# Adaptive layer-norm block with attention, projection and gated feed-forward

A Trainium2 kernel in raw Bass, and a series of changes to it. Each change is traced through the code, then its result is given.

For each of two batches, five engine programs run side by side, and semaphores wrapped as `Tally` order them, with `past(k)` asking for k + 1 increments. `scores` fills one of three PSUM slots, `maximum` and `exponent` turn it into half a tile of the eight-deep ring `e_v`, and `attend` follows `LAG` tiles later, summing one head into `acc`, which spans two PSUM banks. When a head ends, the vector and scalar engines copy `acc` into `ost` and raise `took_low` and `took_high`; `split_head` on the pool engine and `store_head` on the sync queue then send it to DRAM. Within a batch, the next head's first `attend` waits on both semaphores before it overwrites `acc`. After attention, a loop over 32 token tiles runs the projection, the gated feed-forward and the residual sum, and reuses the PSUM regions.

## The inputs

The reference program's inputs, by name, type and shape:

~~~text
L0_attn_x: float32 [2, 2048, 256]
L0_attn_query_proj: float32 [16, 16, 256]
L0_attn_key_proj: float32 [16, 16, 256]
L0_attn_value_proj: float32 [16, 64, 256]
L0_attn_output_proj: float32 [256, 16, 64]
L0_ffn_w_gate: float32 [704, 256]
L0_ffn_w_up: float32 [704, 256]
L0_ffn_w_down: float32 [256, 704]
L0_c: float32 [2, 256]
L0_wmod: float32 [256, 1536]
~~~

## The kernel

This version passes the check below. Parts that the changes do not touch are left out, as marked.

~~~python
import concourse.bass as bass
from concourse import mybir
from contextlib import ExitStack
F32 = mybir.dt.float32
F16 = mybir.dt.float16
BF16 = mybir.dt.bfloat16
I32 = mybir.dt.int32
F32R = mybir.dt.float32r
ALU = mybir.AluOpType
ACT = mybir.ActivationFunctionType
AX = mybir.AxisListType
B, N, D, H, VD, F = 2, 2048, 256, 16, 64, 704
HV = H * VD
P = 128
NT = N // P
EPS = 1e-5
BELOW_ONE = 1.0 - 2.0 ** -24
SNAP = 1.5 * 2.0 ** 22
EXPONENT = 0x7F800000
SQUARE = (2.0 ** 23 / 12.0) ** 0.5
FLOOR = 5461.0 * 1024.0
LEAST = 1e-30
GROUP = 4
NG = NT // GROUP
JT = H * NT
JG = JT // GROUP
UNITS = 2 * JT
LAG = 7
ERING = 8
EARLY = 9
FCH = 6
TILES = B * NT
QUADS = TILES // GROUP
V_AT, E_AT = 98272, 163808
WV_AT, WO_AT, OST_AT, VP_AT, WGU_AT, WQ_AT, WK_AT = 90080, 81888, 73696, 67552, 56288, 54240, 52192
HI_AT, ST_AT = 48096, 35808
class Tally:
    def __init__(self, sem, step=1):
        self.sem, self.step = sem, step
    def past(self, k):
        return self.sem, self.step * (k + 1)
class Own:
    def __init__(self, sem):
        self.sem, self.n = sem, 0
    def next(self):
        self.n += 1
        return self.sem, self.n
# ... lines 48 to 64 left out
def adaln_block(nc, x, cT, wmod, wq, wk, wv, wo, wgu, wd, out):
    ctx = ExitStack()
    with ctx:
        def sb(name, shape, dt=F32):
            return ctx.enter_context(nc.sbuf_tensor(name, shape, dt))
        def place(name, shape, at, dt=F32):
            return nc.alloc_sbuf_tensor_at(name, shape, dt, offset=at)
        def tally(name, step=1):
            return Tally(ctx.enter_context(nc.semaphore(name)), step)
        def own(name):
            return Own(ctx.enter_context(nc.semaphore(name)))
        pe, act, dve, pool, sp = nc.tensor, nc.scalar, nc.vector, nc.gpsimd, nc.sync
        qk_d = nc.dram_tensor("qk_parts", [B, 2, 2, 256, N], F16).ap()
        o_d = nc.dram_tensor("o_heads", [B, 2, HV, N], F32).ap()
        rows_d = nc.dram_tensor("mod_rows", [4, B, D], F32).ap()
# ... lines 80 to 126 left out
        slot = [ctx.enter_context(nc.psum_tensor(f"slot{i}", [P, 1024], F32)) for i in range(3)]
        acc = ctx.enter_context(nc.psum_tensor("acc", [P, 1024], F32))
        quarter = [slot[2][:, 0:512], slot[2][:, 512:1024], acc[:, 0:512], acc[:, 512:1024]]
        def region(tensor, at, *shape):
            size = 1
            for s in shape:
                size *= s
            v = tensor[:, at:at + size]
            if len(shape) == 2:
                return v.rearrange("p (a b) -> p a b", b=shape[1])
            if len(shape) == 3:
                return v.rearrange("p (a b c) -> p a b c", b=shape[1], c=shape[2])
            return v
        def blocks(ap):
            return ap.rearrange("p (a b) -> p a b", b=16)
        def wide(ap, nb):
            return ap.unsqueeze(2).to_broadcast([P, nb, 16])
        wgu_r = region(v_sb, 13568, 11, D)
        wd_r = [region(v_sb, 10752, F), region(v_sb, 10752 + F, F)]
        w_xn = place("w_xn", [P, 1408], OST_AT)
        w_big = vp[:, :, :, :, :].rearrange("p a b c d -> p (a b c d)")[:, 0:1408]
        wm = region(v_sb, 4480, 2, 1536)
# ... lines 149 to 194 left out
        def down_at(i):
            return acc[:, 512:512 + D] if i + 1 < TILES else acc[:, 0:D]
        def mix_range(i):
            return 0 if 0 <= i - 3 < TILES else F, F + D if 0 <= i - 1 < TILES else F
# ... lines 199 to 227 left out
        var2_made, hid_mul, out_made = tally("var2_made"), tally("hid_mul"), tally("out_made")
        mix_normal, mix_added, mix_snapped = tally("mix_normal"), tally("mix_added"), tally("mix_snapped")
        xq_low, hq_low = tally("xq_low"), tally("hq_low")
        dve_own = own("dve_own")
        mod_mm, rows_mm, tok_turned, qk_mm = tally("mod_mm"), tally("rows_mm"), tally("tok_turned"), tally("qk_mm")
        v_mm, gu_turn, dn_turn, scored = tally("v_mm"), tally("gu_turn"), tally("dn_turn"), tally("scored")
        half_attended = tally("half_attended")
        attended, bound_mm, proj_mm, x_turned = tally("attended"), tally("bound_mm"), tally("proj_mm"), tally("x_turned")
        gate_mm, up_mm, h_turned, down_mm = tally("gate_mm"), tally("up_mm"), tally("h_turned"), tally("down_mm")
        rstd2_made = tally("rstd2_made")
        uses, last_uses = bank_uses()
        def values_copied(b, i, c):
            if i < EARLY:
                return v_act.past(b * (NT + EARLY) + 2 * i + c)
            return v_dve.past(b * (NT - EARLY) + i - EARLY) if c else v_act.past(b * (NT + EARLY) + EARLY + i)
# ... lines 243 to 254 left out
        def quarter_of(b, kind, n):
            return quarter[uses[b][kind, n][0]]
        def normalised(b, g):
            return xn_made.past(b * NG + g)
        def load_x(b, g):
            sp.dma_start(x_v[:, g * GROUP:(g + 1) * GROUP, :],
                         x_t[b][:, g * GROUP:(g + 1) * GROUP, :]).then_inc(got_x[g].sem, 16)
        def load_qk_weights():
            sp.dma_start(wq_s[:, :, :], wq.rearrange("(k p) n -> p k n", p=P)).then_inc(got_qkw.sem, 16)
            sp.dma_start(wk_s[:, :, :], wk.rearrange("(k p) n -> p k n", p=P)).then_inc(got_qkw.sem, 16)
        def load_stack(b, h):
            s = h % 2
            if h >= 2:
                sp.wait_ge(*scored.past(b * UNITS + 2 * ((h - 2) * NT + NT - 1) + 1))
            rows = slice(h * 16, h * 16 + 16)
            q, k = qk_d[b, 0, :, rows, :], qk_d[b, 1, :, rows, :]
            odd = q.rearrange("a r (f c n) -> c a r f n", c=2, n=512)
            for c in range(2):
                for t in range(2):
                    at = c * 64 + t * 32
                    sp.dma_start(stq[at:at + 32, s, :].rearrange("p (f n) -> p f n", n=512),
                                 odd[c]).then_inc(stack_in[s].sem, 16)
                    sp.dma_start(stk[at:at + 32, s, :], k[t:t + 1].to_broadcast([2, 16, N])).then_inc(stack_in[s].sem, 16)
        def store_head(b, h):
            sp.wait_ge(*head_split.past(4 * (b * H + h) + 3))
            for part, src in enumerate((ost_hi[:, :].bitcast(F32), ost[:, :])):
                for half in range(2):
                    sp.dma_start(o_d[b, part, h * VD:(h + 1) * VD, half * 1024:(half + 1) * 1024],
                                 src[half * VD:(half + 1) * VD, :]).then_inc(o_out.sem, 16)
        def load_heads(u):
            b, r = divmod(u, NT // 2)
            if u >= 2:
                sp.wait_ge(*proj_mm.past(2 * u - 3))
            sp.wait_ge(*o_out.past(b * H + H - 1))
            for part in range(2):
                sp.dma_start(o_r[:, u % 2, part].bitcast(F32),
                             o_d[b, part, :, r * 256:(r + 1) * 256].rearrange("(c p) n -> p c n", p=P)).then_inc(o_in[u % 2].sem, 16)
        def load_tokens(q):
            b, r = divmod(q, NG)
            if q >= 2:
                sp.wait_ge(*x2_made.past(GROUP * q - GROUP - 1))
            sp.dma_start(xi_r[q % 2], x_t[b][:, r * GROUP:(r + 1) * GROUP, :]).then_inc(x_in[q % 2].sem, 16)
# ... lines 297 to 366 left out
        def products(o, pairs):
            for n, (xl, xh, wl, wh) in enumerate(pairs):
                for m, (a, w) in enumerate(((xh, wh), (xh, wl), (xl, wh))):
                    mm = pe.matmul(o, a, w, start=(n == 0 and m == 0), stop=(n == len(pairs) - 1 and m == 2))
            return mm
        def idle_turns(o, n):
            for _ in range(n):
                pe.transpose(o[:, 0:P], ident[:, :], ident[:, :])
        def turn_tokens(b, g):
# ... lines 376 to 379 left out
            elif b:
                pe.wait_ge(*exped.past(b * UNITS - 1))
            elif g == 1:
                pe.wait_ge(*ratio_made.past(0))
            if b == 0 and g == 0:
                pe.wait_ge(*made_ident.past(1))
            for k in range(2):
                for i in range(GROUP):
                    mm = pe.transpose(z[:, k * 512 + i * P:k * 512 + (i + 1) * P],
                                      xn_r[:, g, i, k * P:(k + 1) * P], ident[:, :])
            mm.then_inc(tok_turned.sem)
        def take_quarter(b, kind, n):
            q, before = uses[b][kind, n]
            if before:
                pe.wait_ge(*quarter_read(before))
            elif b == 0 and q < 2:
                pe.wait_ge(*mod_cols.past(0))
            elif b and q < 2:
                pe.wait_ge(*exped.past(b * UNITS - 1))
            elif b:
                pe.wait_ge(*took_high.past(b * H - 1))
            return quarter[q]
        def bounds():
            pe.wait_ge(*wsq_made.past(0))
            pe.wait_ge(*most_made.past(0))
            for o in range(2):
                for r in range(2):
                    at = 4 * o + 2 * r
                    for k in range(2):
                        mm = pe.matmul(slot[1][:, at:at + 2], wsq[o][:, k, r * P:(r + 1) * P], most[:, 0, k, :],
                                       start=(k == 0), stop=(k == 1))
            mm.then_inc(bound_mm.sem)
        def queries_keys(b, g, r):
            w_lo, w_hi = (wq_lo, wq_hi) if r < 2 else (wk_lo, wk_hi)
            rows = r % 2
            o = take_quarter(b, "qk", (b * NG + g) * 4 + r)
            products(o, [(w_lo[:, k, rows * P:(rows + 1) * P], w_hi[:, k, rows * P:(rows + 1) * P],
                          hT_lo[g][:, k, :], hT_hi[g][:, k, :]) for k in range(2)]).then_inc(qk_mm.sem)
        def values(b, i, c):
            g, m = divmod(i, GROUP)
            o = take_quarter(b, "v", 2 * (b * NT + i) + c)
            products(o, [(hT_lo[g][:, k, m * P:(m + 1) * P], hT_hi[g][:, k, m * P:(m + 1) * P],
                          wv_lo[:, k, c * 512:(c + 1) * 512], wv_hi[:, k, c * 512:(c + 1) * 512])
                         for k in range(2)]).then_inc(v_mm.sem)
        def mod_rows_pe():
            pe.wait_ge(*got_mod2.past(0))
            pe.wait_ge(*lines_made.past(0))
            o = take_quarter(0, "rows", 0)
            for k in range(2):
                for t, v in enumerate(row_order):
                    mm = pe.matmul(o[32 * t:32 * t + 32, 0:D], lines[:, k].rearrange("p a b -> p (a b)"),
                                   wm[:, k, 512 + v * D:512 + (v + 1) * D], start=(k == 0), stop=(k == 1))
            mm.then_inc(rows_mm.sem)
        def turn_gate_up():
            pe.wait_ge(*gu_quant.past(1))
            for n in range(6):
                k, lo = n // 3, n % 3 * 4
                o = take_quarter(0, "gu", n)
                for j in range(min(4, 11 - lo)):
                    mm = pe.transpose(o[:, j * P:(j + 1) * P], wgu_r[:, lo + j, k * P:(k + 1) * P], ident[:, :])
                mm.then_inc(gu_turn.sem)
        def turn_down():
            pe.wait_ge(*dn_quant.past(1))
            for n in range(4):
                dt, lo, m = n // 2, (0, 4)[n % 2], (4, 2)[n % 2]
                o = take_quarter(1, "dn", n)
                for j in range(m):
                    w = min(P, F - (lo + j) * P)
                    mm = pe.transpose(o[0:w, j * P:(j + 1) * P],
                                      wd_r[dt][:, (lo + j) * P:(lo + j) * P + w], ident[:, :])
                mm.then_inc(dn_turn.sem)
        def prepare_pe(b):
            if b == 0:
# ... lines 453 to 474 left out
            else:
                turn_gate_up()
        def scores(b, j, half):
            h, i = divmod(j, NT)
            u = 2 * j + half
            s = u % 3
            if half == 0 and i == 0:
                pe.wait_ge(*stack_in[h % 2].past(b * (H // 2) + h // 2))
            if u >= 3:
                pe.wait_ge(*exped.past(b * UNITS + u - 3))
            elif s < 2:
                pe.wait_ge(*tok_out.past(b * NG + 2 + s))
            else:
                for q in range(2):
                    pe.wait_ge(*quarter_read(last_uses[b][q]))
            for c in range(2):
                for side in range(2):
                    mm = pe.matmul(slot[s][side * VD:(side + 1) * VD, c * 512:(c + 1) * 512],
                                   stk[c * 64:c * 64 + 64, h % 2, i * P + side * VD:i * P + (side + 1) * VD],
                                   stq[c * 64:c * 64 + 64, h % 2, half * 512:half * 512 + 512], start=True, stop=True)
            mm.then_inc(scored.sem)
        def attend(b, n):
            pair, step = divmod(n, 4)
            j = 2 * pair + step % 2
            last = step >= 2
            h, i = divmod(j, NT)
            g, gi = divmod(j, GROUP)
            if step == 0 and gi == 0:
                pe.wait_ge(*vp_made.past(b * JG + g))
            if step == 0 and i == 0 and h:
                pe.wait_ge(*took_low.past(b * H + h - 1))
                pe.wait_ge(*took_high.past(b * H + h - 1))
            elif step == 0 and i == 0:
                for q in range(2, 4):
                    pe.wait_ge(*quarter_read(last_uses[b][q]))
            if step == 2:
                pe.wait_ge(*half_attended.past(b * JT // 2 + pair))
            for side in range(2):
                c = (pair + last + side) % 2
                rows = slice(side * 64, side * 64 + 64)
                for half in range(2):
                    n0 = half * 1024 + c * 512
                    mm = pe.matmul(acc[half * VD:(half + 1) * VD, c * 512:(c + 1) * 512], vp[rows, g % 3, gi, half, :],
                                   e_v[rows, j % ERING, n0:n0 + 512], start=(i == 0 and not last),
                                   stop=(i == NT - 1 and last))
            if step == 1:
                mm.then_inc(half_attended.sem)
            if last:
                mm.then_inc(attended.sem)
        def project(i):
            u, r = divmod(i, 2)
            b = i // NT
            if r == 0:
                pe.wait_ge(*o_in[u % 2].past(u // 2))
            if i % NT == 0:
                pe.wait_ge(*wo_split.past(8 * b + 7))
            if i < 3:
                pe.wait_ge(*exped.past(B * UNITS - 1))
            elif i == 3:
                pe.wait_ge(*took_high.past(B * H - 1))
            else:
                pe.wait_ge(*x2_made.past(i - 1))
            products(proj[i], [(o_r[:, u % 2, 1, c, r * P:(r + 1) * P], o_r[:, u % 2, 0, c, r * P:(r + 1) * P],
                                wo_lo[b][:, c, :], wo_hi[b][:, c, :]) for c in range(8)]).then_inc(proj_mm.sem)
        def turn_x(i):
            pe.wait_ge(*in_scaled.past(i))
            if i:
                pe.wait_ge(*xq_low.past(i - 1))
            else:
                pe.wait_ge(*took_high.past(B * H - 1))
            for k in range(2):
                mm = pe.transpose(acc[:, 768 + k * P:768 + (k + 1) * P],
                                  mix_q[:, (i + 1) % 2, F + k * P:F + (k + 1) * P], ident[:, :])
            mm.then_inc(x_turned.sem)
        def down(i):
            b = i // NT
            pe.wait_ge(*hq_low.past(i))
            if i % NT == 0:
                pe.wait_ge(*wdb_low.past(b))
            if i == TILES - 1:
                pe.wait_ge(*x2_made.past(TILES - 1))
            elif i:
                pe.wait_ge(*out_made.past(i - 1))
            products(down_at(i), [(hqT_lo[:, i % 2, c, :], hqT_hi[i % 2][:, c // 2, c % 2 * P:(c % 2 + 1) * P], wdb_lo[b][:, c, :],
                                            wdb_hi[b][:, c, :]) for c in range(FCH)]).then_inc(down_mm.sem)
        def turn_h(i):
            pe.wait_ge(*hid_scaled.past(i))
# ... lines 562 to 565 left out
            for c in range(FCH):
                mm = pe.transpose(tp[:, c * P:(c + 1) * P], mix_q[:, (i + 3) % 2, c * P:(c + 1) * P], ident[:, :])
            mm.then_inc(h_turned.sem)
        def gate_up(i):
            pe.wait_ge(*xq_low.past(i))
# ... lines 571 to 576 left out
            for w in range(2):
                for c in range(2):
                    n0 = w * F + c * 352
                    mm = products(gu[w][:, c * 512:c * 512 + 352],
                                  [(xqT_lo[:, i % 2, k, :], xqT_hi[:, i % 2, k, :], wgu_lo[:, k, n0:n0 + 352],
                                    wgu_hi[k][:, n0:n0 + 352]) for k in range(2)])
                mm.then_inc((up_mm if w else gate_mm).sem)
        def tensor_program():
            pe.wait_ge(*made_ident.past(1))
            idle_turns(acc, 26)
            pe.wait_ge(*got_mod.past(0))
            pe.wait_ge(*c_silu.past(0))
            for j in range(4):
                for k in range(2):
                    mm = pe.matmul(slot[2][:, 2 * j:2 * j + 2], wm[:, k, j * P:(j + 1) * P], sc4[:, 1, k, :],
                                   start=(k == 0), stop=(k == 1))
            mm.then_inc(mod_mm.sem)
            idle_turns(acc, 6)
            for b in range(B):
                prepare_pe(b)
                for j in range(JT + LAG):
                    if j == JT + 3 and b == B - 1:
                        project(0)
                        project(1)
                    jv = j - LAG
                    ends = jv % NT == NT - 1
                    for half in range(2):
                        if j < JT:
                            scores(b, j, half)
                        if jv >= 0 and not ends:
                            attend(b, 2 * jv + half)
                        if jv >= 0 and ends and half == 0:
                            attend(b, 2 * jv)
                            attend(b, 2 * jv + 1)
                    if j < NT - EARLY:
                        for c in range(2):
                            values(b, EARLY + j, c)
                    if b + 1 < B and j in (JT + 3, JT + 5):
                        turn_tokens(b + 1, (j - JT) // 2 - 1)
            project(2)
            for i in range(2, TILES + 4):
# ... lines 618 to 629 left out
                if i >= 4:
                    down(i - 4)
        def high(dst, src):
            return act.copy(dst, src)
        def take_tokens(b, g):
            z = slot[g % 2]
            act.wait_ge(*tok_turned.past(b * NG + g))
            if b == 0 and g == 0:
                act.wait_ge(*mod_cols.past(0))
            if b and g < 2:
                act.wait_ge(*attended.past(b * JT - 6 + g))
            for dst in (hT[g], hT_hi[g]):
                for k in range(2):
                    ins = act.activation(dst[:, k, :], z[:, k * 512:(k + 1) * 512], ACT.Identity,
                                         bias=sa[:, k, b:b + 1], scale=a1[:, k, b:b + 1])
            ins.then_inc(tok_out.sem)
        def part_act(b, g, r):
# ... lines 647 to 652 left out
            act.activation(part_r[g % 2][:, r, 0, :], quarter_of(b, "qk", n), ACT.Copy,
                           scale=even[:, r // 2, r % 2, b:b + 1]).then_inc(part_high.sem)
        def take_values_act(b, i):
            if i == 0:
                act.wait_ge(*normalised(b, NG - 1))
            if b == 0 and i == 4:
                act.wait_ge(*rows_mm.past(0))
            if b == 0 and i == 10:
                act.wait_ge(*rows_made.past(0))
            if b == 0 and i == 12:
                act.wait_ge(*rows_out.past(0))
            for c in range(2 if i < EARLY else 1):
                n = 2 * (b * NT + i) + c
                act.wait_ge(*v_mm.past(n))
                act.copy(v_sb[:, i * HV + c * 512:i * HV + (c + 1) * 512], quarter_of(b, "v", n)).then_inc(v_act.sem)
        def prepare_act(b):
            if b == 0:
                act.wait_ge(*got_qkw.past(0))
                high(wq_hi[:, :, :], wq_s[:, :, :])
                high(wk_hi[:, :, :], wk_s[:, :, :]).then_inc(wqk_high.sem)
                act.activation(wsq[0], wq_s[:, :, :], ACT.Square)
                act.activation(wsq[1], wk_s[:, :, :], ACT.Square).then_inc(wsq_made.sem)
                take_tokens(0, 0)
            else:
                act.wait_ge(*attended.past(b * JT - 1))
            for g in range(NG):
                for r in range(4):
# ... lines 680 to 684 left out
                if b == 0 and g == 0:
                    act.wait_ge(*got_wv.past(0))
                    high(wv_hi[:, :, :], wv_s[:, :, :]).then_inc(wv_high.sem)
            for i in range(EARLY):
                take_values_act(b, i)
            if b == 0:
                for n in range(6):
                    k, lo = n // 3, n % 3 * 4
                    m = min(4, 11 - lo)
                    act.wait_ge(*gu_turn.past(n))
                    act.copy(wguT[:, k, lo * P:(lo + m) * P], quarter_of(b, "gu", n)[:, 0:m * P]).then_inc(gu_turned.sem)
            else:
                for n in range(4):
# ... lines 698 to 700 left out
                    for j, r, c in ((0, P, 4),) if lo == 0 else ((0, P, 1), (1, VD, 1)):
                        act.copy(wdT[0:r, lo + j:lo + j + c, dt * P:(dt + 1) * P],
                                 o[0:r, j * P:(j + c) * P].rearrange("p (a b) -> p a b", b=P)).then_inc(dn_turned.sem)
        def exponent(b, j, half):
            g, i = divmod(j, GROUP)
            u = 2 * j + half
            act.wait_ge(*maxed.past(b * UNITS + u))
            if half == 0 and j >= ERING:
                act.wait_ge(*attended.past(b * JT + j - ERING))
            act.activation(e_v[:, j % ERING, half * 1024:(half + 1) * 1024], slot[u % 3][:, :], ACT.Exp,
                           bias=nm[:, g % 4, i, half:half + 1], accum_out=ssum[:, g % 4, i, half:half + 1]).then_inc(exped.sem)
        def attend_act(b):
            act.wait_ge(*v_mm.past(2 * (b * NT + EARLY) - 1))
            for p in range(2):
                for r in range(4):
                    act.wait_ge(*part_out[p][r].past(b * NG // 2 + 1))
            for j in range(JT + LAG):
                jv = j - LAG
                if j == ERING - 2:
                    act.wait_ge(*v_mm.past(2 * (b * NT + 3 * GROUP) - 1))
                if j == ERING - 1:
                    act.wait_ge(*v_mm.past(2 * (b * NT + NT) - 1))
                if b + 1 < B and j in (JT + 4, JT + 6):
                    take_tokens(b + 1, (j - JT) // 2 - 2)
                for half in range(2):
                    if half == 0 and jv >= 0 and jv % NT == NT - 1:
                        h = jv // NT
                        act.wait_ge(*attended.past(b * JT + jv))
                        if b * H + h >= 1:
                            act.wait_ge(*o_out.past(b * H + h - 1))
                        act.copy(ost[:, 512:1024], acc[:, 512:1024])
                        act.wait_ge(*took_low.past(b * H + h))
                        act.copy(ost[:, 256:512], acc[:, 256:512]).then_inc(took_high.sem)
                    if half == 0 and j % GROUP == 0 and GROUP <= j <= JT:
                        g = j // GROUP - 1
                        act.wait_ge(*diff_made.past(b * JG + g))
                        act.activation(cor[:, g % 4], dlt[:, g % 4], ACT.Exp).then_inc(cor_made.sem)
                    if j < JT:
                        exponent(b, j, half)
                    if half == 0 and j < NT - EARLY:
                        take_values_act(b, EARLY + j)
                if j == JT + 2 and b == B - 1:
                    act.wait_ge(*vp_made.past(B * JG - 1))
                    for k in range(2):
                        high(wgu_hi[k][:, :], wguT[:, k, :]).then_inc(wgu_high.sem)
                    stretch(0)
                    square(1)
                    stretch(1)
        def split_down_act(b):
            act.wait_ge(*wd_folded.past(b * FCH + FCH - 1))
            high(wdb_hi[b][:, :, :], wdb[b][:, :, :]).then_inc(wdb_high.sem)
        def square(i):
            lo, hi = mix_range(i)
            act.wait_ge(*mix_normal.past(i - 1))
            act.activation(mix_sq[:, lo:hi], mix_n[:, lo:hi], ACT.Square, scale=SQUARE).then_inc(mix_squared.sem)
        def stretch(i):
            act.wait_ge(*rstd2_made.past(i))
            if i:
                act.wait_ge(*input_made.past(i - 1))
            act.activation(zx, x2_r[:, i % 7, :], ACT.Identity, bias=shift[:, i % 2:i % 2 + 1],
                           scale=rstd[:, i % 2, 0:1]).then_inc(zx_made.sem)
        def take_x(i):
            act.wait_ge(*x_turned.past(i))
            if i >= 2:
                act.wait_ge(*up_mm.past(i - 2))
            high(xqT_hi[:, i % 2].rearrange("p a b -> p (a b)"), acc[:, 768:1024]).then_inc(xq_high.sem)
        def take_h(i):
            act.wait_ge(*h_turned.past(i))
            if i >= 2:
                act.wait_ge(*down_mm.past(i - 2))
            high(hqT_hi[i % 2], tp[:, 0:768].rearrange("p (a b) -> p a b", b=D)).then_inc(hq_high.sem)
        def silu(i):
            act.wait_ge(*gate_mm.past(i))
            if i >= 2:
                act.wait_ge(*hid_mul.past(i - 2))
            act.activation(sg[:, i % 2, :].rearrange("p (a b) -> p a b", b=352),
                           gu[0][:, :].rearrange("p (a b) -> p a b", b=512)[:, :, 0:352], ACT.Silu).then_inc(silu_made.sem)
        def scalar_program():
            act.dma_start(sc4[:, 0], cT).then_inc(got_c.sem, 16)
            act.dma_start(wm[:, :, 0:512], wm_d[:, :, 0:512]).then_inc(got_mod.sem, 16)
            act.wait_ge(*got_c.past(0))
            act.activation(sc4[:, 1], sc4[:, 0], ACT.Exp, scale=-1.0).then_inc(c_exp.sem)
            for b in range(B):
                prepare_act(b)
                attend_act(b)
            act.wait_ge(*attended.past(B * JT - 1))
            for i in range(2, TILES + 4):
                if i <= TILES + 1:
# ... lines 789 to 792 left out
                    take_h(i - 4)
                if i <= TILES + 2:
                    square(i)
                if i <= TILES + 1:
                    silu(i - 2)
                if i == 2:
                    split_down_act(0)
                if i == NT:
                    split_down_act(1)
        def low(eng, dst, full, hi):
            return eng.tensor_tensor(dst, full, hi.bitcast(F32), ALU.subtract)
        def settle(ins):
            sem, n = dve_own.next()
            ins.then_inc(sem)
            dve.wait_ge(sem, n)
        def stats(b, g):
            dve.wait_ge(*got_x[g].past(b))
            for i in range(GROUP):
                ins = dve.bn_stats(st6[:, g, i, :], x_v[:, g * GROUP + i, :])
            settle(ins)
            for i in range(GROUP):
                ins = dve.bn_aggr(mv[:, g, i, :], st6[:, g, i, :])
            settle(ins)
            dve.tensor_scalar(ve[:, g, :], mv[:, g, :, 1], EPS, None, ALU.add).then_inc(var_made.sem)
        def normalise(b, g):
            dve.wait_ge(*rstd_made.past(b * NG + g))
            if b:
                dve.wait_ge(*attended.past(b * JT - 8 + g // 2))
            for i in range(GROUP):
                ins = dve.tensor_scalar(xn_r[:, g, i, :], x_v[:, g * GROUP + i, :], mv[:, g, i, 0:1],
                                        rstd[:, g, i:i + 1], ALU.subtract, ALU.mult)
            ins.then_inc(xn_made.sem)
        def low_tokens(b, g):
            dve.wait_ge(*tok_out.past(b * NG + g))
            low(dve, hT_lo[g][:, :, :], hT[g], hT_hi[g][:, :, :]).then_inc(tok_low.sem)
        def weight_step(b, n):
            part, s = divmod(n, 9)
# ... lines 830 to 835 left out
            if n == 0 and b == 1:
                dve.wait_ge(*got_wd.past(0))
                dve.wait_ge(*o_out.past(H - 1))
            if s == 0:
                ins = dve.tensor_reduce(amax, blocks(src), AX.X, ALU.max, apply_absolute_value=True)
# ... lines 841 to 854 left out
            else:
                dve.tensor_tensor(blocks(src), blocks(xn), wide(scale, nb), ALU.mult).then_inc((dn_quant if b else gu_quant).sem)
                return
            settle(ins)
# ... lines 859 to 865 left out
            dve.scalar_tensor_tensor(size, sign, -1.0, src, ALU.add, ALU.mult).then_inc(rows_read.sem)
            dve.wait_ge(*rows_read.past(0))
            settle(dve.tensor_scalar(size, size, 0.25, None, ALU.max))
            dve.scalar_tensor_tensor(gate, sign, -1.0, size, ALU.add, ALU.mult).then_inc(rows_made.sem)
        def level():
            dve.wait_ge(*bound_mm.past(0))
            settle(dve.tensor_scalar(bound[:, :, :, :], slot[1][:, 0:8].rearrange("p (o r b) -> p o r b", r=2, b=B),
                                     LEAST, None, ALU.max))
            settle(dve.reciprocal(even[:, 1], bound[:, 1]))
            dve.tensor_tensor(bound[:, 0], bound[:, 0], even[:, 1], ALU.mult).then_inc(ratio_made.sem)
            dve.wait_ge(*root_made.past(0))
            settle(dve.tensor_scalar(bound[:, 0].bitcast(I32), bound[:, 1].bitcast(I32), EXPONENT, None, ALU.bitwise_and))
            dve.reciprocal(even[:, 1], bound[:, 0])
            dve.tensor_scalar(even[:, 0], bound[:, 0], 0.25, None, ALU.mult).then_inc(even_made.sem)
            dve.wait_ge(*even_made.past(0))
        def part_dve(b, g, r):
            n = (b * NG + g) * 4 + r
            dve.wait_ge(*part_high.past(n))
            dve.scalar_tensor_tensor(part_r[g % 2][:, r, 1, :], quarter_of(b, "qk", n), even[:, r // 2, r % 2, b:b + 1],
                                     part_r[g % 2][:, r, 0, :], ALU.mult, ALU.subtract).then_inc(part_low.sem)
        def take_values_dve(b, i):
            tile = b * NT + i
            dve.wait_ge(*v_mm.past(2 * tile + 1))
            if b == 0 and i == 12:
                dve.wait_ge(*rows_out.past(0))
            if b == 0 and i == 13:
                dve.wait_ge(*gu_turn.past(5))
            if b and i == 10:
                dve.wait_ge(*dn_turn.past(3))
            dve.tensor_copy(v_sb[:, i * HV + 512:(i + 1) * HV], quarter_of(b, "v", 2 * tile + 1)).then_inc(v_dve.sem)
        def prepare_dve(b):
            if b == 0:
                dve.wait_ge(*wqk_high.past(0))
                dve.wait_ge(*wsq_made.past(0))
                low(dve, wq_lo[:, :, :], wq_s[:, :, :], wq_hi[:, :, :])
                low(dve, wk_lo[:, :, :], wk_s[:, :, :], wk_hi[:, :, :]).then_inc(wqk_low.sem)
                stats(0, 1)
                low_tokens(0, 0)
# ... lines 904 to 921 left out
            for s in range(step, 18):
                if b == 0 and s == 13:
                    mod_rows_dve()
                weight_step(b, s)
        def maximum(b, j, half):
            g, i = divmod(j, GROUP)
            u = 2 * j + half
            dve.wait_ge(*scored.past(b * UNITS + u))
            dve.tensor_reduce(nm[:, g % 4, i, half:half + 1], slot[u % 3][:, :], AX.X, ALU.max, negate=True).then_inc(maxed.sem)
        def attend_dve(b):
            for j in range(JT + LAG):
                jv = j - LAG
                for half in range(2):
                    if j < JT:
                        maximum(b, j, half)
                    if half == 0 and jv >= 0 and jv % NT == NT - 1:
                        h = jv // NT
                        dve.wait_ge(*attended.past(b * JT + jv))
                        if b * H + h >= 1:
                            dve.wait_ge(*o_out.past(b * H + h - 1))
                        dve.tensor_copy(ost[:, 0:256], acc[:, 0:256]).then_inc(took_low.sem)
                if j < NT - EARLY:
                    take_values_dve(b, EARLY + j)
                if j == JT + 2 and b + 1 < B:
                    stats(b + 1, 0)
                    stats(b + 1, 1)
                    normalise(b + 1, 0)
                    normalise(b + 1, 1)
                    stats(b + 1, 2)
                    low_tokens(b + 1, 0)
                    stats(b + 1, 3)
                    normalise(b + 1, 2)
                if j == JT + 6 and b + 1 < B:
                    low_tokens(b + 1, 1)
                    normalise(b + 1, 3)
                if j == JT + 2 and b == B - 1:
                    dve.wait_ge(*wgu_high.past(1))
                    dve.wait_ge(*attended.past(B * JT - 5))
                    dve.wait_ge(*got_rows.past(0))
                    for i in range(2):
                        token_moments(i)
                        low(dve, wgu_lo[:, i, :], wguT[:, i, :], wgu_hi[i][:, :]).then_inc(wgu_low.sem)
                    mix_normalise(1)
                    mix_snap(1)
# ... lines 966 to 978 left out
        def hidden_product(i):
            dve.wait_ge(*up_mm.past(i))
            dve.wait_ge(*silu_made.past(i))
            dve.tensor_tensor(mix[:, 0:F].rearrange("p (a b) -> p a b", b=352),
                              sg[:, i % 2, :].rearrange("p (a b) -> p a b", b=352),
                              gu[1][:, :].rearrange("p (a b) -> p a b", b=512)[:, :, 0:352], ALU.mult).then_inc(hid_mul.sem)
# ... lines 985 to 1009 left out
        def low_x(i):
            dve.wait_ge(*xq_high.past(i))
            low(dve, xqT_lo[:, i % 2].rearrange("p a b -> p (a b)"), acc[:, 768:1024],
                xqT_hi[:, i % 2].rearrange("p a b -> p (a b)")).then_inc(xq_low.sem)
        def low_h(i):
            dve.wait_ge(*hq_high.past(i))
            low(dve, hqT_lo[:, i % 2].rearrange("p (a c) b -> p a (c b)", a=3), tp[:, 0:768].rearrange("p (a b) -> p a b", b=D),
                hqT_hi[i % 2]).then_inc(hq_low.sem)
        def finish(i):
            dve.wait_ge(*down_mm.past(i))
            if i >= 3:
                dve.wait_ge(*out_out[i % 3].past(i // 3 - 1))
            dve.tensor_tensor(outb[:, i % 3, :], x2_r[:, i % 7, :], down_at(i), ALU.add).then_inc(out_made.sem)
        def split_down_dve(b):
            dve.wait_ge(*wdb_high.past(b))
            low(dve, wdb_lo[b][:, :, :], wdb[b][:, :, :], wdb_hi[b][:, :, :]).then_inc(wdb_low.sem)
        def vector_program():
            dve.wait_ge(*got_c.past(0))
            dve.wait_ge(*c_exp.past(0))
            settle(dve.tensor_scalar(sc4[:, 2], sc4[:, 1], 1.0, None, ALU.add))
            settle(dve.reciprocal(sc4[:, 3], sc4[:, 2]))
            dve.tensor_tensor(sc4[:, 1], sc4[:, 0], sc4[:, 3], ALU.mult).then_inc(c_silu.sem)
            stats(0, 0)
            normalise(0, 0)
            dve.wait_ge(*mod_mm.past(0))
            dve.tensor_copy(sa[:, :, :], slot[2][:, 0:4].rearrange("p (k b) -> p k b", b=B))
            dve.tensor_scalar(a1[:, :, :], slot[2][:, 4:8].rearrange("p (k b) -> p k b", b=B),
                              1.0, None, ALU.add).then_inc(mod_cols.sem)
            dve.wait_ge(*mod_cols.past(0))
            dve.tensor_copy(lines[:, :, :, :], sc4[:, 1].unsqueeze(2).to_broadcast([P, 2, 16, B])).then_inc(lines_made.sem)
            dve.scalar_tensor_tensor(most[:, 0], a1[:, :, :], float(D), a1[:, :, :], ALU.mult, ALU.mult)
            settle(dve.tensor_tensor(most[:, 1], sa[:, :, :], sa[:, :, :], ALU.mult))
            dve.tensor_tensor(most[:, 0], most[:, 0], most[:, 1], ALU.add).then_inc(most_made.sem)
            for b in range(B):
                prepare_dve(b)
                attend_dve(b)
            token_moments(2)
            for i in range(2, TILES + 5):
                if 3 <= i < TILES + 3:
                    hidden_product(i - 3)
                if i <= TILES + 2:
                    mix_normalise(i)
                if i <= TILES + 1:
                    low_x(i - 2)
                if 4 <= i < TILES + 4 and i != TILES + 2:
                    low_h(i - 4)
                if i >= 5:
                    finish(i - 5)
                if i + 1 < TILES:
                    token_moments(i + 1)
                if i <= TILES + 2:
                    mix_snap(i)
                if i == TILES + 2:
                    low_h(i - 4)
                if i == 3:
                    split_down_dve(0)
                if i == NT:
                    split_down_dve(1)
        def inverse_root(b, g):
            pool.wait_ge(*var_made.past(b * NG + g))
            if b == 0 and g == 0:
                pool.wait_ge(*made_half.past(0))
            pool.tensor_tensor(rstd[:, g, :], ve[:, g, :], mhalf[:, :], ALU.pow).then_inc(rstd_made.sem)
        def fold_wo(b, c):
# ... lines 1074 to 1082 left out
            pool.wait_ge(sem, n)
            low(pool, wo_lo[b][:, c, :], w[:, c, :], wo_hi[b][:, c, :]).then_inc(wo_split.sem)
        def split_head(b, h, p):
            if p == 0:
                pool.wait_ge(*took_low.past(b * H + h))
                pool.wait_ge(*took_high.past(b * H + h))
            part = slice(p * 256, (p + 1) * 256)
            sem, n = pool_own.next()
            pool.tensor_copy(ost_hi[:, part], ost[:, part]).then_inc(sem)
            pool.wait_ge(sem, n)
            low(pool, ost[:, part].bitcast(F32R), ost[:, part], ost_hi[:, part]).then_inc(head_split.sem)
        def fold_wd(b, c):
            if b == 0 and c == 0:
                pool.wait_ge(*dn_turned.past(5))
            pool.tensor_tensor(wdb[b][:, c, :], wdT[:, c, :], gb[:, b, :], ALU.mult).then_inc(wd_folded.sem)
        def prepare_pool(b):
            if b == 0:
                inverse_root(0, 1)
                pool.wait_ge(*ratio_made.past(0))
                pool.tensor_tensor(bound[:, 1], bound[:, 0], quarter4[:, :, :], ALU.pow).then_inc(root_made.sem)
                for g in range(2, NG):
                    inverse_root(b, g)
# ... lines 1105 to 1184 left out
        def spread_input(i):
            pool.wait_ge(*zx_made.past(i))
            pool.tensor_tensor(zx, zx, cb1[:, i // NT, :], ALU.mult).then_inc(spread.sem)
            pool.wait_ge(*spread.past(i))
            if i:
                pool.wait_ge(*mix_normal.past(i - 1))
            pool.tensor_tensor(mix[:, F:F + D], zx, sbr[:, i // NT, :], ALU.add).then_inc(input_made.sem)
# ... lines 1192 to 1236 left out
_OUT = (B * N, D)
def kernel(**inputs):
# ... lines 1239 to 1256 left out
    for name, v in laid.items():
        v = _np.ascontiguousarray(v)
        arrays[f"in_{name}"] = v
        args.append(nc.dram_tensor(f"in_{name}", v.shape, _mybir.dt.from_np(v.dtype), kind="ExternalInput").ap())
    args.append(nc.dram_tensor("out_0", _OUT, _mybir.dt.float32, kind="ExternalOutput").ap())
# ... lines 1262 to 1265 left out
~~~

## The check

Each version is built for the chip and then run in the instruction-level simulator with its race detector on. The run must end, and the outputs must be finite and agree with the reference within bounds. A version can fail by a data race (a PSUM bank conflict among them), a semaphore race, a deadlock, NaN or inf, wrong values, a read of memory that it has not written, or a refusal by the build. The simulator fills memory that was never written with NaN and refuses most reads of bytes that still belong to an earlier tile.

## Change 1, to the kernel above

~~~diff
--- before.py
+++ after.py
@@ -397,7 +397,7 @@
             elif b and q < 2:
                 pe.wait_ge(*exped.past(b * UNITS - 1))
             elif b:
-                pe.wait_ge(*took_high.past(b * H - 1))
+                pe.wait_ge(*(took_low if q == 2 else took_high).past(b * H - 1))
             return quarter[q]
         def bounds():
             pe.wait_ge(*wsq_made.past(0))
@@ -531,7 +531,7 @@
             if i < 3:
                 pe.wait_ge(*exped.past(B * UNITS - 1))
             elif i == 3:
-                pe.wait_ge(*took_high.past(B * H - 1))
+                pe.wait_ge(*took_low.past(B * H - 1))
             else:
                 pe.wait_ge(*x2_made.past(i - 1))
             products(proj[i], [(o_r[:, u % 2, 1, c, r * P:(r + 1) * P], o_r[:, u % 2, 0, c, r * P:(r + 1) * P],
@@ -599,15 +599,15 @@
                         project(0)
                         project(1)
                     jv = j - LAG
-                    ends = jv % NT == NT - 1
+                    begins = jv > 0 and jv % NT == 0
                     for half in range(2):
                         if j < JT:
                             scores(b, j, half)
-                        if jv >= 0 and not ends:
+                        if jv >= 0 and not begins:
                             attend(b, 2 * jv + half)
-                        if jv >= 0 and ends and half == 0:
-                            attend(b, 2 * jv)
-                            attend(b, 2 * jv + 1)
+                    if begins:
+                        attend(b, 2 * jv)
+                        attend(b, 2 * jv + 1)
                     if j < NT - EARLY:
                         for c in range(2):
                             values(b, EARLY + j, c)
@@ -723,22 +723,20 @@
                 if b + 1 < B and j in (JT + 4, JT + 6):
                     take_tokens(b + 1, (j - JT) // 2 - 2)
                 for half in range(2):
-                    if half == 0 and jv >= 0 and jv % NT == NT - 1:
+                    if half == 1 and jv >= 0 and jv % NT == NT - 1:
                         h = jv // NT
                         act.wait_ge(*attended.past(b * JT + jv))
                         if b * H + h >= 1:
                             act.wait_ge(*o_out.past(b * H + h - 1))
-                        act.copy(ost[:, 512:1024], acc[:, 512:1024])
-                        act.wait_ge(*took_low.past(b * H + h))
-                        act.copy(ost[:, 256:512], acc[:, 256:512]).then_inc(took_high.sem)
+                        act.copy(ost[:, 512:1024], acc[:, 512:1024]).then_inc(took_high.sem)
+                    if j < JT:
+                        exponent(b, j, half)
+                    if half == 0 and j < NT - EARLY:
+                        take_values_act(b, EARLY + j)
                     if half == 0 and j % GROUP == 0 and GROUP <= j <= JT:
                         g = j // GROUP - 1
                         act.wait_ge(*diff_made.past(b * JG + g))
                         act.activation(cor[:, g % 4], dlt[:, g % 4], ACT.Exp).then_inc(cor_made.sem)
-                    if j < JT:
-                        exponent(b, j, half)
-                    if half == 0 and j < NT - EARLY:
-                        take_values_act(b, EARLY + j)
                 if j == JT + 2 and b == B - 1:
                     act.wait_ge(*vp_made.past(B * JG - 1))
                     for k in range(2):
@@ -934,12 +932,12 @@
                 for half in range(2):
                     if j < JT:
                         maximum(b, j, half)
-                    if half == 0 and jv >= 0 and jv % NT == NT - 1:
-                        h = jv // NT
-                        dve.wait_ge(*attended.past(b * JT + jv))
-                        if b * H + h >= 1:
-                            dve.wait_ge(*o_out.past(b * H + h - 1))
-                        dve.tensor_copy(ost[:, 0:256], acc[:, 0:256]).then_inc(took_low.sem)
+                if 0 <= jv < JT and jv % NT == NT - 1:
+                    h = jv // NT
+                    dve.wait_ge(*attended.past(b * JT + jv))
+                    if b * H + h >= 1:
+                        dve.wait_ge(*o_out.past(b * H + h - 1))
+                    dve.tensor_copy(ost[:, 0:256], acc[:, 0:256]).then_inc(took_low.sem)
                 if j < NT - EARLY:
                     take_values_dve(b, EARLY + j)
                 if j == JT + 2 and b + 1 < B:
~~~

The change defers the next head's first two `attend` units instead of running a head's last two together, moves the `acc` copies and the `cor` activation later in their iterations, and makes `took_high` follow the copy of columns 512 to 1023. Two things are to be checked: whether every `ost` column is written from `acc` before `split_head` reads it, and whether every wait on `attended` can be met.

For part `p`, `split_head` first reads `ost[:, part]`, columns 256p to 256p + 255, once `took_low` and `took_high` have risen. The kernel above fills those columns with three copies: 0 to 255 on the vector engine, 512 to 1023 and 256 to 511 on the scalar engine. The diff deletes `act.copy(ost[:, 256:512], acc[:, 256:512])`, and the two copies left keep their ranges, which makes 768 of 1,024 columns. Both semaphores still rise for the first head, so `pool.tensor_copy(ost_hi[:, part], ost[:, part])` with p = 1 reads 256 columns that did not come from `acc`. `w_xn`, 1,408 words wide, is placed at `OST_AT`, the offset named for `ost`, so those bytes still belong to it.

The waits on `attended` can be met. A head's last unit issues after `scores(b, j, 1)`, which needs the exponent of unit 2j - 2, and the scalar program issues that one before its copy at half 1. Apart from `vp_made`, the deferred units wait only on copies that earlier units release. The missing quarter of `ost` alone breaks the version.

Verdict: it reads memory that it has not written, or goes out of bounds.

Result: the version read memory that it had not written, or went out of bounds.

~~~text
RuntimeError: Attempt to read data for sbuf tensor ost_60 (id: 28) accessed memory that's potentially conflicting with
  - w_xn_63 (line 71, 
~~~

## Change 2, to the kernel above

~~~diff
--- before.py
+++ after.py
@@ -231,7 +231,7 @@
         dve_own = own("dve_own")
         mod_mm, rows_mm, tok_turned, qk_mm = tally("mod_mm"), tally("rows_mm"), tally("tok_turned"), tally("qk_mm")
         v_mm, gu_turn, dn_turn, scored = tally("v_mm"), tally("gu_turn"), tally("dn_turn"), tally("scored")
-        half_attended = tally("half_attended")
+        half_attended, front_attended = tally("half_attended"), tally("front_attended")
         attended, bound_mm, proj_mm, x_turned = tally("attended"), tally("bound_mm"), tally("proj_mm"), tally("x_turned")
         gate_mm, up_mm, h_turned, down_mm = tally("gate_mm"), tally("up_mm"), tally("h_turned"), tally("down_mm")
         rstd2_made = tally("rstd2_made")
@@ -397,7 +397,7 @@
             elif b and q < 2:
                 pe.wait_ge(*exped.past(b * UNITS - 1))
             elif b:
-                pe.wait_ge(*took_high.past(b * H - 1))
+                pe.wait_ge(*(took_low if q == 2 else took_high).past(b * H - 1))
             return quarter[q]
         def bounds():
             pe.wait_ge(*wsq_made.past(0))
@@ -521,6 +521,30 @@
                 mm.then_inc(half_attended.sem)
             if last:
                 mm.then_inc(attended.sem)
+        def attend_part(b, n, part):
+            pair, step = divmod(n, 4)
+            j = 2 * pair + step % 2
+            last = step >= 2
+            h, i = divmod(j, NT)
+            g, gi = divmod(j, GROUP)
+            if step == 2 and part == 0:
+                pe.wait_ge(*front_attended.past(b * H + h))
+            if step == 2 and part == 1:
+                pe.wait_ge(*half_attended.past(b * JT // 2 + pair))
+            for side in range(2):
+                c = (pair + last + side) % 2
+                rows = slice(side * 64, side * 64 + 64)
+                at = c * 512 + part * 256
+                for half in range(2):
+                    n0 = half * 1024 + at
+                    mm = pe.matmul(acc[half * VD:(half + 1) * VD, at:at + 256], vp[rows, g % 3, gi, half, :],
+                                   e_v[rows, j % ERING, n0:n0 + 256], start=False, stop=(i == NT - 1 and last))
+            if step == 1 and part == 0:
+                mm.then_inc(front_attended.sem)
+            if step == 1 and part == 1:
+                mm.then_inc(half_attended.sem)
+            if last and part == 1:
+                mm.then_inc(attended.sem)
         def project(i):
             u, r = divmod(i, 2)
             b = i // NT
@@ -531,7 +555,7 @@
             if i < 3:
                 pe.wait_ge(*exped.past(B * UNITS - 1))
             elif i == 3:
-                pe.wait_ge(*took_high.past(B * H - 1))
+                pe.wait_ge(*took_low.past(B * H - 1))
             else:
                 pe.wait_ge(*x2_made.past(i - 1))
             products(proj[i], [(o_r[:, u % 2, 1, c, r * P:(r + 1) * P], o_r[:, u % 2, 0, c, r * P:(r + 1) * P],
@@ -598,16 +622,21 @@
                     if j == JT + 3 and b == B - 1:
                         project(0)
                         project(1)
-                    jv = j - LAG
-                    ends = jv % NT == NT - 1
                     for half in range(2):
+                        n = 2 * (j - LAG) + half
+                        left = 2 * NT - 1 - n % (2 * NT)
                         if j < JT:
                             scores(b, j, half)
-                        if jv >= 0 and not ends:
-                            attend(b, 2 * jv + half)
-                        if jv >= 0 and ends and half == 0:
-                            attend(b, 2 * jv)
-                            attend(b, 2 * jv + 1)
+                        if n < 0 or left == 0:
+                            continue
+                        if left in (1, 2, 3):
+                            attend_part(b, n, 1)
+                        else:
+                            attend(b, n)
+                        if left in (2, 3, 4):
+                            attend_part(b, n + 1, 0)
+                        if left == 1:
+                            attend(b, n + 1)
                     if j < NT - EARLY:
                         for c in range(2):
                             values(b, EARLY + j, c)
@@ -728,9 +757,7 @@
                         act.wait_ge(*attended.past(b * JT + jv))
                         if b * H + h >= 1:
                             act.wait_ge(*o_out.past(b * H + h - 1))
-                        act.copy(ost[:, 512:1024], acc[:, 512:1024])
-                        act.wait_ge(*took_low.past(b * H + h))
-                        act.copy(ost[:, 256:512], acc[:, 256:512]).then_inc(took_high.sem)
+                        act.copy(ost[:, 512:1024], acc[:, 512:1024]).then_inc(took_high.sem)
                     if half == 0 and j % GROUP == 0 and GROUP <= j <= JT:
                         g = j // GROUP - 1
                         act.wait_ge(*diff_made.past(b * JG + g))
@@ -939,7 +966,7 @@
                         dve.wait_ge(*attended.past(b * JT + jv))
                         if b * H + h >= 1:
                             dve.wait_ge(*o_out.past(b * H + h - 1))
-                        dve.tensor_copy(ost[:, 0:256], acc[:, 0:256]).then_inc(took_low.sem)
+                        dve.tensor_copy(ost[:, 0:512], acc[:, 0:512]).then_inc(took_low.sem)
                 if j < NT - EARLY:
                     take_values_dve(b, EARLY + j)
                 if j == JT + 2 and b + 1 < B:
~~~

The change splits a head's closing `attend` units into column parts through `attend_part` and `front_attended`, and divides the `acc` copy between engines by bank. Two things are to be checked: whether every unit of the last two tiles adds both parts to `acc` exactly once, and whether matmuls from different row halves never write the same `acc` bank at once when step 2 waits on `front_attended`.

Within a head n % 32 runs from 0 to 31 and `left` is 31 minus that. At 27 the unit runs whole, then `attend_part(b, n + 1, 0)` opens unit 28. Units 28, 29 and 30 each get part 0 one step early and part 1 at their own step. Unit 31 runs whole behind unit 30 and is skipped at `left == 0`. Every part is added once.

In pair 7, `c = (pair + last + side) % 2` sends unit 29's side 1, rows 64 to 127, to c = 0, and unit 30's side 0, rows 0 to 63, to c = 0 as well. The issue order is unit 29 part 0, which raises `front_attended`, unit 29 part 1, which raises `half_attended`, then unit 30 part 0, which waits on `front_attended` alone.

That wait can pass while unit 29 part 1 still writes `acc` columns 256 to 511. Unit 30 part 0 writes columns 0 to 255 of the same 2 KiB bank and partitions. The Trainium skill's page "PSUM — Partial Sum Buffer" counts two row tiles writing one bank and quadrant as a collision.

Verdict: it fails with a data race.

Result: the version failed with a data race.

~~~text
PsumBankConflict: PSUM bank conflict (core 0): PE WRITE(acc) and the earlier PE WRITE(acc) both use PSUM bank 6, partitions 0-31, and nothing orders them: the earlier instruction is PE instruction #715 and engine PE is only synchronized with PE instructions through #708. PSUM collision: two Tensor Engine matmuls from different row tiles (stationary operands at SBUF partitions 64 and 0, tiling mode 64x64) write the same PSUM bank quadrant (partitions 0-63 and 0-63) without ordering. The PE array runs different row tiles of one tiling mode concurrently; on trn2 this is NRT error 1004 (PSUM_COLLISION) at 4 or more fp32 columns per matmul and silently wrong sums at 1-2 columns. Order the two with a semaphore wait, or put them on different banks. (neuron-cc's scheduler fences such pairs, in a pass concourse does not run; Tile serializes the accesses to each PSUM bank.)
[cut]
~~~

## Change 3, to the kernel above

This one passes the check and is taken as given; a later change starts from it.

~~~diff
--- before.py
+++ after.py
@@ -26,6 +26,8 @@
 JG = JT // GROUP
 UNITS = 2 * JT
 LAG = 7
+LEAD = 6
+BEHIND = 13
 ERING = 8
 EARLY = 9
 FCH = 6
@@ -531,7 +533,7 @@
             if i < 3:
                 pe.wait_ge(*exped.past(B * UNITS - 1))
             elif i == 3:
-                pe.wait_ge(*took_high.past(B * H - 1))
+                pe.wait_ge(*took_low.past(B * H - 1))
             else:
                 pe.wait_ge(*x2_made.past(i - 1))
             products(proj[i], [(o_r[:, u % 2, 1, c, r * P:(r + 1) * P], o_r[:, u % 2, 0, c, r * P:(r + 1) * P],
@@ -598,16 +600,14 @@
                     if j == JT + 3 and b == B - 1:
                         project(0)
                         project(1)
-                    jv = j - LAG
-                    ends = jv % NT == NT - 1
                     for half in range(2):
+                        n = 2 * j + half - BEHIND
                         if j < JT:
                             scores(b, j, half)
-                        if jv >= 0 and not ends:
-                            attend(b, 2 * jv + half)
-                        if jv >= 0 and ends and half == 0:
-                            attend(b, 2 * jv)
-                            attend(b, 2 * jv + 1)
+                        if n == 1:
+                            attend(b, 0)
+                        if 1 <= n < UNITS:
+                            attend(b, n)
                     if j < NT - EARLY:
                         for c in range(2):
                             values(b, EARLY + j, c)
@@ -715,7 +715,7 @@
                 for r in range(4):
                     act.wait_ge(*part_out[p][r].past(b * NG // 2 + 1))
             for j in range(JT + LAG):
-                jv = j - LAG
+                jv = j - LEAD
                 if j == ERING - 2:
                     act.wait_ge(*v_mm.past(2 * (b * NT + 3 * GROUP) - 1))
                 if j == ERING - 1:
@@ -723,7 +723,7 @@
                 if b + 1 < B and j in (JT + 4, JT + 6):
                     take_tokens(b + 1, (j - JT) // 2 - 2)
                 for half in range(2):
-                    if half == 0 and jv >= 0 and jv % NT == NT - 1:
+                    if half == 1 and 0 <= jv < JT and jv % NT == NT - 1:
                         h = jv // NT
                         act.wait_ge(*attended.past(b * JT + jv))
                         if b * H + h >= 1:
@@ -930,16 +930,16 @@
             dve.tensor_reduce(nm[:, g % 4, i, half:half + 1], slot[u % 3][:, :], AX.X, ALU.max, negate=True).then_inc(maxed.sem)
         def attend_dve(b):
             for j in range(JT + LAG):
-                jv = j - LAG
+                jv = j - LEAD
                 for half in range(2):
                     if j < JT:
                         maximum(b, j, half)
-                    if half == 0 and jv >= 0 and jv % NT == NT - 1:
-                        h = jv // NT
-                        dve.wait_ge(*attended.past(b * JT + jv))
-                        if b * H + h >= 1:
-                            dve.wait_ge(*o_out.past(b * H + h - 1))
-                        dve.tensor_copy(ost[:, 0:256], acc[:, 0:256]).then_inc(took_low.sem)
+                if 0 <= jv < JT and jv % NT == NT - 1:
+                    h = jv // NT
+                    dve.wait_ge(*attended.past(b * JT + jv))
+                    if b * H + h >= 1:
+                        dve.wait_ge(*o_out.past(b * H + h - 1))
+                    dve.tensor_copy(ost[:, 0:256], acc[:, 0:256]).then_inc(took_low.sem)
                 if j < NT - EARLY:
                     take_values_dve(b, EARLY + j)
                 if j == JT + 2 and b + 1 < B:
~~~

## Change 4, on top of change 3

~~~diff
--- before.py
+++ after.py
@@ -533,7 +533,7 @@
             if i < 3:
                 pe.wait_ge(*exped.past(B * UNITS - 1))
             elif i == 3:
-                pe.wait_ge(*took_low.past(B * H - 1))
+                pe.wait_ge(*took_high.past(B * H - 1))
             else:
                 pe.wait_ge(*x2_made.past(i - 1))
             products(proj[i], [(o_r[:, u % 2, 1, c, r * P:(r + 1) * P], o_r[:, u % 2, 0, c, r * P:(r + 1) * P],
~~~

The change makes `project(3)` wait on the last `took_high` instead of the last `took_low`. Two things are to be checked: whether the last `took_high` increment is reached without needing anything that the tensor program issues after that wait, and whether it implies that both engines have finished reading the `acc` columns that `proj[3]` overwrites.

`took_high.past(B * H - 1)` asks for 32 increments, one per head. The last comes from the scalar program at j = JT + 5, half 1, where `jv` is 255 and `attended` must reach 512. `attend(b, 511)` gives that increment at 2j + half = 524, which is j = JT + 6, half 0, inside the `j` loop. The only projections in that loop are `project(0)` and `project(1)`, and `project(2)` follows it. The scalar program's `stretch(0)`, `square(1)` and `stretch(1)` at j = JT + 2 serve tiles 0 and 1, projected at j = JT + 3. Its other waits at j = JT + 5 are the store of the previous head and `took_low`, whose copy needs the same 512. Nothing issued after the new wait is needed.

The vector engine copies `acc[:, 0:256]` and raises `took_low`. The scalar engine copies columns 512 to 1023, waits on `took_low.past(b * H + h)`, copies 256 to 511, and raises `took_high` with that copy. Its queue is strict FIFO, as the Trainium skill's page "PSUM — Partial Sum Buffer" states. The increment therefore stands behind all three reads, 1,024 columns in both banks, before `project(3)` writes.

Verdict: it passes the check.

Result: the version passed the check.

## Change 5, to the kernel above

This one passes the check and is taken as given; later changes start from it.

~~~diff
--- before.py
+++ after.py
@@ -231,7 +231,7 @@
         dve_own = own("dve_own")
         mod_mm, rows_mm, tok_turned, qk_mm = tally("mod_mm"), tally("rows_mm"), tally("tok_turned"), tally("qk_mm")
         v_mm, gu_turn, dn_turn, scored = tally("v_mm"), tally("gu_turn"), tally("dn_turn"), tally("scored")
-        half_attended = tally("half_attended")
+        half_attended, front_attended = tally("half_attended"), tally("front_attended")
         attended, bound_mm, proj_mm, x_turned = tally("attended"), tally("bound_mm"), tally("proj_mm"), tally("x_turned")
         gate_mm, up_mm, h_turned, down_mm = tally("gate_mm"), tally("up_mm"), tally("h_turned"), tally("down_mm")
         rstd2_made = tally("rstd2_made")
@@ -520,6 +520,30 @@
             if step == 1:
                 mm.then_inc(half_attended.sem)
             if last:
+                mm.then_inc(attended.sem)
+        def attend_part(b, n, part):
+            pair, step = divmod(n, 4)
+            j = 2 * pair + step % 2
+            last = step >= 2
+            h, i = divmod(j, NT)
+            g, gi = divmod(j, GROUP)
+            if step == 2 and part == 0:
+                pe.wait_ge(*front_attended.past(b * H + h))
+            if step == 2 and part == 1:
+                pe.wait_ge(*half_attended.past(b * JT // 2 + pair))
+            for side in range(2):
+                c = (pair + last + side) % 2
+                rows = slice(side * 64, side * 64 + 64)
+                at = c * 512 + part * 256
+                for half in range(2):
+                    n0 = half * 1024 + at
+                    mm = pe.matmul(acc[half * VD:(half + 1) * VD, at:at + 256], vp[rows, g % 3, gi, half, :],
+                                   e_v[rows, j % ERING, n0:n0 + 256], start=False, stop=(i == NT - 1 and last))
+            if step == 1 and part == 0:
+                mm.then_inc(front_attended.sem)
+            if step == 1 and part == 1:
+                mm.then_inc(half_attended.sem)
+            if last and part == 1:
                 mm.then_inc(attended.sem)
         def project(i):
             u, r = divmod(i, 2)
~~~

## Change 6, on top of change 5

~~~diff
--- before.py
+++ after.py
@@ -397,7 +397,7 @@
             elif b and q < 2:
                 pe.wait_ge(*exped.past(b * UNITS - 1))
             elif b:
-                pe.wait_ge(*took_high.past(b * H - 1))
+                pe.wait_ge(*(took_low if q == 2 else took_high).past(b * H - 1))
             return quarter[q]
         def bounds():
             pe.wait_ge(*wsq_made.past(0))
@@ -555,7 +555,7 @@
             if i < 3:
                 pe.wait_ge(*exped.past(B * UNITS - 1))
             elif i == 3:
-                pe.wait_ge(*took_high.past(B * H - 1))
+                pe.wait_ge(*took_low.past(B * H - 1))
             else:
                 pe.wait_ge(*x2_made.past(i - 1))
             products(proj[i], [(o_r[:, u % 2, 1, c, r * P:(r + 1) * P], o_r[:, u % 2, 0, c, r * P:(r + 1) * P],
@@ -752,9 +752,7 @@
                         act.wait_ge(*attended.past(b * JT + jv))
                         if b * H + h >= 1:
                             act.wait_ge(*o_out.past(b * H + h - 1))
-                        act.copy(ost[:, 512:1024], acc[:, 512:1024])
-                        act.wait_ge(*took_low.past(b * H + h))
-                        act.copy(ost[:, 256:512], acc[:, 256:512]).then_inc(took_high.sem)
+                        act.copy(ost[:, 512:1024], acc[:, 512:1024]).then_inc(took_high.sem)
                     if half == 0 and j % GROUP == 0 and GROUP <= j <= JT:
                         g = j // GROUP - 1
                         act.wait_ge(*diff_made.past(b * JG + g))
@@ -963,7 +961,7 @@
                         dve.wait_ge(*attended.past(b * JT + jv))
                         if b * H + h >= 1:
                             dve.wait_ge(*o_out.past(b * H + h - 1))
-                        dve.tensor_copy(ost[:, 0:256], acc[:, 0:256]).then_inc(took_low.sem)
+                        dve.tensor_copy(ost[:, 0:512], acc[:, 0:512]).then_inc(took_low.sem)
                 if j < NT - EARLY:
                     take_values_dve(b, EARLY + j)
                 if j == JT + 2 and b + 1 < B:
~~~

The change has the vector engine copy `acc` columns 0 to 511 and the scalar engine columns 512 to 1023, drops the wait between them, and adjusts the waits in `take_quarter` and `project`. Two things are to be checked: whether each reuse of `acc` waits on the semaphore covering its columns, and whether all of `ost` is written before `split_head` reads it.

`quarter[2]` is `acc[:, 0:512]` and `quarter[3]` is `acc[:, 512:1024]`, each 512 fp32 columns, one bank. The vector copy reads only the first and the scalar copy only the second, so the two may run together without the dropped wait. In `take_quarter` the last `elif b:` is reached only with q of 2 or 3, and each now waits on the one reader of its bank. Within a batch, a new head's first `attend` waits on both semaphores; the batch's first head waits on the last readers of both quarters.

`turn_x(0)` writes columns 768 to 1023 behind `took_high`. `down_at` holds columns 512 to 767 until the last tile, which takes `acc[:, 0:D]` after `x2_made`, the semaphore that also separates projections from tile 4 on. That leaves the first bank for the projections in `acc`, and the one copy that reads it raises `took_low`.

The copies write 512 + 512 = 1,024 columns of `ost`. Each semaphore rises once per head, and `split_head` waits on both at `p == 0` before any of its four 256-column parts. Both copies keep the `o_out` wait, so no stored head is overwritten early.

Verdict: it passes the check.

Result: the version passed the check.
